# A change to a kernel

A Trainium2 kernel in raw Bass. Each change is traced through the code before it is run; then its result is given, and at the end why.

## The inputs

The reference program's inputs, by name, type and shape:

~~~text
x: float32 [6250, 256]
src: int32 [200000]
dst: int32 [200000]
edge_attr_64: float32 [200000, 64]
edge_weight: float32 [200000]
L0_gnn_weight: float32 [256, 256]
L0_gnn_attn_l: float32 [4, 64]
L0_gnn_attn_r: float32 [4, 64]
L1_gnn_ln_g: float32 [256]
L1_gnn_ln_b: float32 [256]
L1_gnn_Wq: float32 [256, 256]
L1_gnn_bq: float32 [256]
L1_gnn_Wk: float32 [256, 256]
L1_gnn_bk: float32 [256]
L1_gnn_Wv: float32 [256, 256]
L1_gnn_bv: float32 [256]
L1_gnn_Wo: float32 [256, 256]
L1_gnn_bo: float32 [256]
L1_gnn_Wdk: float32 [256, 64]
L1_gnn_bdk: float32 [256]
L1_gnn_Wdv: float32 [256, 64]
L1_gnn_bdv: float32 [256]
~~~

## The kernel

This version passes the check below. Parts that the changes do not touch are left out, as marked.

~~~python
import math
from contextlib import ExitStack
import concourse.bass as bass
from concourse import mybir
P = 128
F32 = mybir.dt.float32
F32R = mybir.dt.float32r
BF16 = mybir.dt.bfloat16
I32 = mybir.dt.int32
U32 = mybir.dt.uint32
ALU = mybir.AluOpType
# ... lines 12 to 18 stand in the diff
HEADS = 4
DH = H // HEADS
R = 64
# ... lines 22 to 26 left out
def gnn_kernel(nc, x, x_turned, src_tiles, dst_tiles, edge_weight_tiles, src_first, dst_first, attr_groups, n_edges,
               weight, attn_l, attn_r, ln_g, ln_b, wqkv_t, bqkv, wo_t, bo, wd_t, bd, out):
    N = x.shape[0]
    BLOCKS = src_tiles.shape[1] // BLOCK_TILES
    TILES = -(-N // P)
    NP = (TILES + 1) * P
    FULL, REST = N // P, N % P
    TAB = H + 2 * HEADS
    SPARE_TILES, SPARE_ROWS = divmod(BLOCKS * BLOCK - n_edges, P)
    assert SPARE_TILES <= BLOCKS
    xt_tab = nc.dram_tensor("xt_tab", (TILES * P, TAB), F32, kind="Internal").ap()
    q_tab = nc.dram_tensor("q_tab", (NP, 2 * H), F32, kind="Internal").ap()
    kv_tab = nc.dram_tensor("kv_tab", (TILES * P, 2 * H), F32, kind="Internal").ap()
    sum_tab = nc.dram_tensor("sum_tab", (NP, H), F32, kind="Internal").ap()
    with ExitStack() as top:
        def keep(name, shape, dt):
            return top.enter_context(nc.sbuf_tensor(name, shape, dt))
        x_sb = keep("x_sb", [P, TILES, H], F32)
        ident = keep("ident", [P, P], F32)
        ident_bf = keep("ident_bf", [P, P], BF16)
        iota = keep("iota", [P, P, GROUP], BF16)
# ... lines 48 to 60 stand in the diff
            whole = [t for t in x_parts[j] if (t + 1) * P <= N]
            if whole:
                sp.dma_start(x_sb[:, whole[0]:whole[-1] + 1, :],
                             x[whole[0] * P:(whole[-1] + 1) * P, :].rearrange("(i p) c -> p i c", p=P)).then_inc(x_landed[j], 16)
            for t in x_parts[j]:
                if t not in whole:
                    sp.dma_start(x_sb[0:N - t * P, t, :], x[t * P:N, :]).then_inc(x_landed[j], 16)
# ... lines 68 to 71 left out
        zeros = keep("zeros", [P, 2 * H], F32)
# ... lines 73 to 80 left out
        with nc.cleanup_on_exit(), ExitStack() as ctx:
            def sb(name, shape, dt):
                return ctx.enter_context(nc.sbuf_tensor(name, shape, dt))
            def psum(name, shape, dt):
                return ctx.enter_context(nc.psum_tensor(name, shape, dt))
            def sem(name):
                return nc.alloc_semaphore(name=name)
# ... lines 88 to 90 left out
            SLOTS = 6
# ... lines 92 to 106 left out
            spread_i = sb("spread_i", [P, BLOCKS], I32)
            further = sb("further", [P, 1], F32)
# ... lines 109 to 116 stand in the diff
            bias_ps = [psum(f"bias_ps{s}", [P, 512], F32) for s in range(2)]
            pad_zero = sem("pad_zero")
            w_landed, ln_landed, dst_landed, dist_landed, bias_landed, wd_landed, small_landed = (
                sem(n) for n in ("w_landed", "ln_landed", "dst_landed", "dist_landed", "bias_landed", "wd_landed", "small_landed"))
            ident_zero, ident_ready, iota_ready = (sem(n) for n in ("ident_zero", "ident_ready", "iota_ready"))
            w_ready = sem("w_ready")
            dve_step, ends_ready, all_ready, cut_step = (
# ... lines 124 to 130 stand in the diff
            landed = [sem(f"landed{i}") for i in range(len(pieces))]
            PAIRS = range(0, TILES, 2)
            LOTS = LOT // 2
            X_FIRST = 4
            stored = [sem(f"stored{j}") for j in range(LOTS)]
            projected, projected_copied = sem("projected"), sem("projected_copied")
            with nc.Block() as block:
                @block.sync
                def _(sp):
                    sp.dma_start(w_ext[:, :, 0:H], weight.rearrange("(k p) n -> p k n", p=P)).then_inc(w_landed, 16)
                    sp.dma_start(attn[:, 0, :], attn_l.rearrange("h d -> (h d)").partition_broadcast(P)).then_inc(w_landed, 16)
                    sp.dma_start(attn[:, 1, :], attn_r.rearrange("h d -> (h d)").partition_broadcast(P)).then_inc(w_landed, 16)
                    sp.dma_start(ln_cols[:, 0, :], ln_g).then_inc(ln_landed, 16)
                    sp.dma_start(ln_cols[:, 1, :], ln_b).then_inc(ln_landed, 16)
                    sp.wait_ge(zero_ready, 1)
                    sp.dma_start(q_tab[TILES * P:NP, :], zeros[:]).then_inc(zeroed, 16)
                    for i, first in enumerate(PAIRS):
                        n = min(2, TILES - first)
                        sp.wait_ge(projected_copied, first + n)
                        span = slice(first * P, (first + n) * P)
                        lot = slice(first % LOT, first % LOT + n)
                        sp.dma_start(xt_tab[span, :].rearrange("(i p) c -> p i c", p=P), xt_out[:, lot, :]).then_inc(stored[i % LOTS], 16)
                        if i == 1:
                            sp.dma_start(dst_i[:], dst_tiles).then_inc(dst_landed, 16)
                        if i == 3:
                            sp.dma_start(dist[:], edge_weight_tiles).then_inc(dist_landed, 16)
                        if i == 5:
                            sp.dma_start(wqkv[:], wqkv_t.rearrange("(k p) n -> p k n", p=P)).then_inc(bias_landed, 16)
                            sp.dma_start(bqkv_rep[:], bqkv.partition_broadcast(P)).then_inc(bias_landed, 16)
                    for j in range(X_FIRST):
                        load_x(sp, j)
                    for j in range(LOTS):
                        sp.wait_ge(stored[j], 16 * len(range(j, len(PAIRS), LOTS)))
                    sp.wait_ge(zeroed, 16)
                @block.gpsimd
                def _(pool):
                    nc.gpsimd.memset(ident[:], 0.0).then_inc(ident_zero, 1)
                    pool.wait_ge(ident_zero, 1)
                    nc.gpsimd.affine_select(out=ident[:], in_=ident[:], compare_op=ALU.not_equal, fill=1.0,
                                            base=0, pattern=[[-1, P]], channel_multiplier=1).then_inc(ident_ready, 1)
# ... lines 171 to 176 stand in the diff
                                            base=0, pattern=[[-1, P]], channel_multiplier=1).then_inc(ident_ready, 1)
                    nc.gpsimd.iota(iota_i[:], pattern=[[1, P]], base=0, channel_multiplier=0).then_inc(iota_ready, 1)
# ... lines 179 to 182 left out
                    pool.dma_start(bd_raw[64:65, :], bd.unsqueeze(0)).then_inc(wd_landed, 16)
                    pool.dma_start(bd_raw[96:97, :], bd.unsqueeze(0)).then_inc(wd_landed, 16)
# ... lines 185 to 197 stand in the diff
                        if i == 1:
                            act.wait_ge(w_landed, 48)
                        first, end = part[0] * P, min((part[-1] + 1) * P, N)
                        act.dma_start(x_t[:, :, first:end], x_turned[:, first:end].rearrange("(k p) n -> p k n", p=P)).then_inc(landed[i], 16)
                    nc.scalar.preload_act_table(ACT.Sin)
                    def copy_projected(t):
                        act.wait_ge(projected, t + 1)
                        if t >= LOT:
                            act.wait_ge(stored[t % LOT // 2], 16 * (t // LOT))
                        nc.scalar.copy(xt_out[:, t % LOT, :], xt_ps[:, t % SLOTS, 0:TAB]).then_inc(projected_copied, 1)
                    def round_weights():
                        act.wait_ge(wd_landed, 64)
                        nc.scalar.copy(wd_hi_lo[:], wd_raw[:]).then_inc(wd_rounded, 1)
                        nc.scalar.copy(wd_bias[0:R, :], wd_raw[0:R, :]).then_inc(wd_rounded, 1)
                        nc.scalar.copy(wd_bias[R:P, :], bd_raw[R:P, :]).then_inc(wd_rounded, 1)
                    def sine():
                        act.wait_ge(angle_ready, 1)
                        nc.scalar.activation(dist[:], wrapped[:], ACT.Sin, bias=half_pi[:], scale=-math.pi / CUTOFF).then_inc(sine_ready, 1)
                    for t in range(TILES):
                        copy_projected(t)
                        if t == TILES // 2:
                            round_weights()
                        if t == TILES - 5:
                            sine()
                @block.tensor
                def _(pe):
                    def bias_products():
                        pe.wait_ge(b_ready, 1)
                        pe.wait_ge(bias_landed, 32)
                        for part, (a, b) in enumerate(((0, 512), (512, 768))):
                            for k in range(2):
                                last = nc.tensor.matmul(bias_ps[part][:, 0:b - a], b_wide[:, k, :], wqkv[:, k, a:b], start=(k == 0), stop=(k == 1))
                            last.then_inc(bias_done, 1)
                    pe.wait_ge(w_ready, 1)
                    for t in range(TILES):
                        if t == 0 or piece_of[t] != piece_of[t - 1]:
                            pe.wait_ge(landed[piece_of[t]], 16)
                        if t == FULL:
                            pe.wait_ge(pad_zero, 1)
                        if t >= SLOTS:
                            pe.wait_ge(projected_copied, t - SLOTS + 1)
                        for k in range(2):
                            last = nc.tensor.matmul(xt_ps[:, t % SLOTS, 0:TAB], x_t[:, k, t * P:(t + 1) * P], w_ext[:, k, :], start=(k == 0), stop=(k == 1))
                        last.then_inc(projected, 1)
                        if t == 32:
                            bias_products()
                @block.vector
                def _(dve):
                    count = [0]
                    def then(ins):
                        count[0] += 1
# ... lines 249 to 256 stand in the diff
                    for a in range(2):
                        last = nc.vector.tensor_tensor(w_attn[:, a, :, :], w_ext[:, :, 0:H], attn[:, a, :].unsqueeze(1).broadcast_to([P, 2, H]), ALU.mult)
                    then(last)
                    for a in range(2):
                        last = nc.vector.tensor_reduce(w_ext[:, :, H + a * HEADS:H + (a + 1) * HEADS],
# ... lines 262 to 266 left out
                    nc.vector.tensor_copy(b_wide[:], ln_apart[:].unsqueeze(2).broadcast_to([P, 2, P])).then_inc(b_ready, 1)
# ... lines 268 to 278 left out
                    nc.vector.tensor_reduce(ends[:, 1, :], by_block, AX.X, ALU.max).then_inc(ends_ready, 1)
                    then(nc.vector.tensor_reduce(ends[:, 0, :], by_block, AX.X, ALU.min))
                    nc.vector.tensor_scalar(ends[:, 0, :], ends[:, 0, :], -1.0, None, ALU.mult).then_inc(ends_ready, 1)
# ... lines 282 to 292 left out
                    then(nc.vector.scalar_tensor_tensor(out=wrapped[:], in0=wrapped[:], scalar=-2 * CUTOFF, in1=dist[:], op0=ALU.mult, op1=ALU.add))
                    then(nc.vector.scalar_tensor_tensor(out=wrapped[:], in0=wrapped[:], scalar=-1.0, in1=wrapped[:], op0=ALU.mult, op1=ALU.max))
                    then(nc.vector.tensor_scalar(wrapped[:], wrapped[:], -CUTOFF, None, ALU.add))
                    nc.vector.scalar_tensor_tensor(out=wrapped[:], in0=wrapped[:], scalar=-1.0, in1=wrapped[:], op0=ALU.mult, op1=ALU.max).then_inc(angle_ready, 1)
                    dve.wait_ge(small_landed, 16 * 4)
# ... lines 298 to 303 stand in the diff
                                                        op0=ALU.mult, op1=ALU.add))
                    for k in range(2):
                        nc.vector.scalar_tensor_tensor(out=wqkv[:, k, :], in0=wqkv[:, k, :], scalar=ln_cols[:, 0, k:k + 1], in1=every_row[:],
                                                       op0=ALU.mult, op1=ALU.add)
# ... lines 308 to 323 left out
                    nc.vector.tensor_tensor(wd_hi_lo[R:P, :], wd_raw[R:P, :], wd_hi_lo[R:P, :], ALU.subtract)
                    nc.vector.tensor_tensor(wd_bias[96:97, :], bd_raw[96:97, :], wd_bias[96:97, :], ALU.subtract)
                    dve.wait_ge(sine_ready, 1)
                    then(nc.vector.tensor_scalar(dist[:], dist[:], -0.5, 0.5, ALU.mult, ALU.add))
# ... lines 328 to 340 stand in the diff
    def sb(self, name, shape, dt):
        return self.ctx.enter_context(self.nc.sbuf_tensor(self.prefix + name, shape, dt))
    def psum(self, name, shape, dt):
        return self.ctx.enter_context(self.nc.psum_tensor(self.prefix + name, shape, dt))
    def sem(self, name):
        return self.nc.alloc_semaphore(name=self.prefix + name)
# ... lines 347 to 353 stand in the diff
    by_scores = xt_tab.rearrange("r (a b) -> (r a) b", b=2 * HEADS)
    C = 5
    HEAD = (2, 3, 3, 4)
    EARLY = len(HEAD)
    LATER, LAST = divmod(TILES - sum(HEAD), C)
    SIZES = HEAD + (C,) * LATER + ((LAST,) if LAST else ())
    CHUNKS = len(SIZES)
    STARTS = [sum(SIZES[:g]) for g in range(CHUNKS)]
    assert sum(SIZES) == TILES
    CHUNK_OF = [g for g in range(CHUNKS) for _ in range(SIZES[g])]
    RING = 2 * C
    DST_RING = 3 * C
    OUT = 6
    SLOTS = 3
    with nc.cleanup_on_exit(), ExitStack() as ctx:
        scope = Scope(nc, ctx, "l0_")
        sb, psum, sem, sems = scope.sb, scope.psum, scope.sem, scope.sems
        by_src = sb("by_src", [P, TILES, 2 * HEADS], F32)
        by_dst = sb("by_dst", [P, DST_RING, TAB], F32)
        score = sb("score", [P, 2, C, HEADS], F32)
        leaky = sb("leaky", [P, 2, C, HEADS], F32)
        top_score = sb("top_score", [P, 2, C], F32)
        prob = sb("prob", [P, 2, C, HEADS], F32)
        total = sb("total", [P, 2, C], F32)
# ... lines 378 to 384 stand in the diff
        padded_var = sb("padded_var", [P, CHUNKS, C], F32)
        unit_var = sb("unit_var", [P, CHUNKS, C], F32)
        padded_unit = sb("padded_unit", [P, CHUNKS, C], F32)
# ... lines 388 to 394 stand in the diff
        kv_out = sb("kv_out", [P, OUT, 2 * H], F32)
        ones = sb("ones", [P, 1], F32)
        turned_ps = psum("turned_ps", [P, 2, 512], F32)
        q_ps = psum("q_ps", [P, SLOTS, 512], F32)
        kv_ps = psum("kv_ps", [P, SLOTS, 2 * H], F32)
# ... lines 400 to 407 stand in the diff
        turned, turned_copied, q_done, kv_done, q_high, q_low, kv_copied = (
# ... lines 409 to 416 stand in the diff
            return slice(t * P, (t + 1) * P)
        zeroed = sem("zeroed")
        blank = [range(a, min(a + 2, TILES + 1)) for a in range(0, TILES + 1, 2)]
        def x_loads(j):
            return len({(t + 1) * P <= N for t in x_parts[j]})
# ... lines 422 to 432 stand in the diff
                                                bass.IndirectOffsetOnAxis(ap=score_idx[:, t:t + 1], axis=0)).then_inc(src_landed[g], 16)
                    for t in chunk(g):
                        if t >= DST_RING:
# ... lines 436 to 448 stand in the diff
                for t in range(TILES):
                    if t % 3 == 0 and X_FIRST + 1 + t // 3 < len(x_parts):
                        load_x(sp, X_FIRST + 1 + t // 3)
                    sp.wait_ge(kv_copied, t + 1)
                    sp.dma_start(kv_tab[rows(t), :], kv_out[:, t % OUT, :]).then_inc(kv_stored[t % OUT], 16)
                    sp.wait_ge(q_low, t + 1)
                    sp.dma_start(q_tab[rows(t), :], q_out[:, t % OUT, :].bitcast(F32)).then_inc(q_stored[t % OUT], 16)
                    if t + len(blank) >= TILES:
                        part = blank[t + len(blank) - TILES]
                        sp.dma_start(sum_tab[part[0] * P:(part[-1] + 1) * P, :].rearrange("(i p) c -> p i c", p=P),
                                     zeros[:, 0:H].unsqueeze(1).broadcast_to([P, len(part), H])).then_inc(zeroed, 16)
                for s in range(OUT):
                    sp.wait_ge(q_stored[s], 16 * len(range(s, TILES, OUT)))
                    sp.wait_ge(kv_stored[s], 16 * len(range(s, TILES, OUT)))
                sp.wait_ge(zeroed, 16 * len(blank))
            @block.tensor
            def _(pe):
                def turn_tile(t):
                    pe.wait_ge(normed_ready, t + 1)
                    if t >= 2:
                        pe.wait_ge(turned_copied, t - 1)
                    for k in range(2):
                        last = nc.tensor.transpose(turned_ps[:, t % 2, k * P:(k + 1) * P], normed[:, t % RING, k * P:(k + 1) * P], ident[:])
                    last.then_inc(turned, 1)
                for t in range(TILES):
                    if t in (0, SIZES[0]):
                        turn_tile(t)
                        turn_tile(t + 1)
                    if SIZES[0] <= t and t + 2 < TILES:
                        turn_tile(t + 2)
                    pe.wait_ge(turned_copied, t + 1)
                    if t >= SLOTS:
                        pe.wait_ge(q_low, t - SLOTS + 1)
                    for k in range(2):
                        last = nc.tensor.matmul(q_ps[:, t % SLOTS, 0:H], normed_t[:, t % SLOTS, k * P:(k + 1) * P], wqkv[:, k, 0:H],
                                                start=(k == 0), stop=(k == 1))
                    last.then_inc(q_done, 1)
                    if t >= SLOTS:
                        pe.wait_ge(kv_copied, t - SLOTS + 1)
                    for k in range(2):
                        last = nc.tensor.matmul(kv_ps[:, t % SLOTS, :], normed_t[:, t % SLOTS, k * P:(k + 1) * P], wqkv[:, k, H:3 * H],
                                                start=(k == 0), stop=(k == 1))
                    last.then_inc(kv_done, 1)
            @block.scalar
            def _(act):
                def copy_turned(t):
# ... lines 495 to 497 left out
                    nc.scalar.activation(normed_t[:, t % SLOTS, :], turned_ps[:, t % 2, 0:H], ACT.Identity, bias=ones[:]).then_inc(turned_copied, 1)
                def round_q(t):
# ... lines 500 to 502 left out
                    nc.scalar.copy(q_out[:, t % OUT, 0:H], q_ps[:, t % SLOTS, 0:H]).then_inc(q_high, 1)
                def copy_kv(t):
# ... lines 505 to 507 left out
                    nc.scalar.copy(kv_out[:, t % OUT, :], kv_ps[:, t % SLOTS, :]).then_inc(kv_copied, 1)
# ... lines 509 to 519 left out
                def root(g):
                    act.wait_ge(inverse_ready, g + 1)
                    nc.scalar.activation(rstd[:, g, :, 0:SIZES[g]], inverse[:, g, :, 0:SIZES[g]], ACT.Sqrt).then_inc(rstd_ready, 1)
                def second_norm(g, i):
                    t = STARTS[g] + i
                    if i == 0:
                        act.wait_ge(shift_ready, g + 1)
# ... lines 527 to 533 stand in the diff
                    if g == 0:
                        probabilities(0)
                    for t in leaving[0:2]:
# ... lines 537 to 555 left out
            def _(dve):
                def low_q(t):
                    if 0 <= t < TILES:
# ... lines 559 to 561 left out
                        nc.vector.tensor_tensor(q_out[:, t % OUT, H:2 * H], q_ps[:, t % SLOTS, 0:H], q_out[:, t % OUT, 0:H], ALU.subtract).then_inc(q_low, 1)
# ... lines 563 to 565 left out
                def scores(g):
# ... lines 567 to 580 left out
                    nc.vector.scalar_tensor_tensor(out=leaky[:, s, 0:n, :], in0=score[:, s, 0:n, :], scalar=SLOPE, in1=score[:, s, 0:n, :],
                                                   op0=ALU.mult, op1=ALU.max).then_inc(leaked, 1)
                def centre(g):
                    s, n = g % 2, SIZES[g]
                    dve.wait_ge(leaked, g + 1)
                    nc.vector.tensor_reduce(top_score[:, s, 0:n], leaky[:, s, 0:n, :], AX.X, ALU.max).then_inc(topped, 1)
                    dve.wait_ge(topped, g + 1)
                    nc.vector.tensor_tensor(score[:, s, 0:n, :], leaky[:, s, 0:n, :], top_score[:, s, 0:n].unsqueeze(2).broadcast_to([P, n, HEADS]),
                                            ALU.subtract).then_inc(centred, 1)
                def alphas(g):
                    s, n = g % 2, SIZES[g]
                    dve.wait_ge(exped, g + 1)
                    nc.vector.tensor_reduce(total[:, s, 0:n], prob[:, s, 0:n, :], AX.X, ALU.add).then_inc(totalled, 1)
                    dve.wait_ge(totalled, g + 1)
                    nc.vector.reciprocal(inverted_total[:, s, 0:n], total[:, s, 0:n]).then_inc(inverted, 1)
                    dve.wait_ge(inverted, g + 1)
                    nc.vector.tensor_tensor(alpha[:, s, 0:n, :], prob[:, s, 0:n, :], inverted_total[:, s, 0:n].unsqueeze(2).broadcast_to([P, n, HEADS]),
# ... lines 598 to 604 stand in the diff
                                dve.wait_ge(alpha_ready, g + 1)
                            nc.vector.tensor_tensor(weighed[:, t % 3, :].rearrange("p (h d) -> p h d", h=HEADS),
                                                    by_dst[:, t % DST_RING, 0:H].rearrange("p (h d) -> p h d", h=HEADS),
                                                    alpha[:, g % 2, i, :].unsqueeze(2).broadcast_to([P, HEADS, DH]), ALU.mult).then_inc(weighed_ready, 1)
# ... lines 609 to 636 stand in the diff
                            centre(g + 1)
                    last.then_inc(var_ready, 1)
                def invert(g):
                    n = SIZES[g]
                    dve.wait_ge(var_ready, g + 1)
                    nc.vector.tensor_scalar(padded_var[:, g, 0:n], mean_var[:, g, 0:n, 1], EPS, None, ALU.add).then_inc(padded, 1)
# ... lines 643 to 645 left out
                    nc.vector.tensor_tensor(unit_var[:, g, 0:n], mean_var[:, g, 0:n, 1], inverse[:, g, 0, 0:n], ALU.mult).then_inc(unit_ready, 1)
                    dve.wait_ge(unit_ready, g + 1)
                    nc.vector.tensor_scalar(padded_unit[:, g, 0:n], unit_var[:, g, 0:n], EPS, None, ALU.add).then_inc(unit_padded, 1)
                    dve.wait_ge(unit_padded, g + 1)
                    nc.vector.reciprocal(unit_inverse[:, g, 0:n], padded_unit[:, g, 0:n]).then_inc(unit_inverted, 1)
                    dve.wait_ge(unit_inverted, g + 1)
                    nc.vector.tensor_tensor(inverse[:, g, 1, 0:n], inverse[:, g, 0, 0:n], unit_inverse[:, g, 0:n], ALU.mult).then_inc(inverse_ready, 1)
# ... lines 653 to 664 stand in the diff
                    leaving = list(chunk(g - 1))
                    if g == 0:
# ... lines 667 to 669 left out
                    late = leaving[4:]
# ... lines 671 to 708 left out
def edge_stage(nc, shared):
    ident_bf, iota, steps, src_tiles, dst_f, cut, window_f, walk, total, pairs_of_visits, wd_hi_lo, wd_bias = (
        shared[n] for n in ("ident_bf", "iota", "steps", "src_tiles", "dst_f", "cut", "window_f", "walk", "total", "pairs_of_visits", "wd_hi_lo", "wd_bias"))
    q_tab, kv_tab, sum_tab, attr_groups, NP, N, BLOCKS = (
        shared[n] for n in ("q_tab", "kv_tab", "sum_tab", "attr_groups", "NP", "N", "BLOCKS"))
# ... lines 714 to 716 left out
    with nc.cleanup_on_exit(), ExitStack() as ctx:
        scope = Scope(nc, ctx, "e_")
        sb, psum, sem, sems = scope.sb, scope.psum, scope.sem, scope.sems
# ... lines 720 to 739 left out
        high_ready, low_ready, hot_ready, turned, hot_t_ready = (
            sems(n, GROUPS) for n in ("high_ready", "low_ready", "hot_ready", "turned", "hot_t_ready"))
        gate_done, silu_ready, q_done, gated_ready, dotted, weighed_ready = (
# ... lines 743 to 763 left out
        with nc.Block() as block:
            @block.sync
            def _(sp):
# ... lines 767 to 790 left out
                def rows_of(register):
                    row = nc.s_assert_within(sp.snap(register), 0, NP - P,
# ... lines 793 to 825 left out
            def _(pool):
# ... lines 827 to 862 left out
            def _(pe):
# ... lines 864 to 927 left out
            def _(act):
# ... lines 929 to 990 left out
            def _(dve):
# ... lines 992 to 1048 left out
                with dve.Fori(0, BLOCKS) as t:
                    n = visits(dve, t)
                    with dve.Fori(0, n) as r:
                        for c in range(GROUPS):
# ... lines 1053 to 1055 left out
                            if c == 0:
                                dve.wait_ge(hot_ready[GROUPS - 1], visit.prev)
                                nc.vector.tensor_scalar(place[:], dst_f[:, bass.ds(t * BLOCK_TILES, BLOCK_TILES)], window_f[:, bass.ds(t, 1)],
                                                        steps[:, bass.ds(r, 1)], ALU.subtract, ALU.subtract).then_inc(place_ready, 1)
# ... lines 1060 to 1075 left out
                for c in range(GROUPS - 1):
# ... lines 1077 to 1082 left out
                                dve.sem_inc(gated_ready[i][p], 1)
                        dot_rows(c, 0)
                        dot_rows(c, 1)
# ... lines 1086 to 1093 stand in the diff
    NORM_LAG = 4
    def cut_up(sizes):
        parts, at = [], 0
        while at < COUNT:
# ... lines 1098 to 1108 left out
    with nc.cleanup_on_exit(), ExitStack() as ctx:
        scope = Scope(nc, ctx, "o_")
        sb, psum, sem, sems = scope.sb, scope.psum, scope.sem, scope.sems
        sums = sb("sums", [P, COUNT, H], F32)
        sums_t = sb("sums_t", [P, SLOTS, 2 * P], F32)
        stats = sb("stats", [P, COUNT, 6], F32)
        mean_var = sb("mean_var", [P, COUNT, 2], F32)
        eps = sb("eps", [P, 1], F32)
        spread_of = sb("spread_of", [P, COUNT], F32)
        rstd = sb("rstd", [P, COUNT], F32)
        shift = sb("shift", [P, COUNT], F32)
# ... lines 1120 to 1126 stand in the diff
            sem(n) for n in ("eps_ready", "var_ready", "root_ready", "rstd_ready", "shift_ready"))
        def span(part):
            return slice(part[0], part[-1] + 1)
        with nc.Block() as block:
            @block.sync
            def _(sp):
                for i, part in enumerate(pieces):
                    sp.dma_start(sums[:, span(part), :],
                                 sum_tab[part[0] * P:(part[-1] + 1) * P, :].rearrange("(i p) c -> p i c", p=P)).then_inc(landed[i], 16)
                for t in range(COUNT):
                    rows = min(P, N - t * P)
# ... lines 1138 to 1154 stand in the diff
                    if t in (part[0] for part in pieces):
                        pe.wait_ge(landed[piece_of[t]], 16)
                    if t >= 2:
                        pe.wait_ge(turned_copied, t - 1)
                    for k in range(2):
                        last = nc.tensor.transpose(turned_ps[:, t % 2, k * P:(k + 1) * P], sums[:, t, k * P:(k + 1) * P], ident[:])
                    last.then_inc(turned, 1)
                turn_tile(0)
                turn_tile(1)
                for t in range(COUNT):
                    if t + 2 < COUNT:
                        turn_tile(t + 2)
# ... lines 1167 to 1175 stand in the diff
                def copy_turned(t):
                    act.wait_ge(turned, t + 1)
                    if t >= SLOTS:
                        act.wait_ge(done, t - SLOTS + 1)
                    nc.scalar.copy(sums_t[:, t % SLOTS, :], turned_ps[:, t % 2, 0:H]).then_inc(turned_copied, 1)
                def root(g):
# ... lines 1182 to 1184 left out
                    nc.scalar.activation(spread_of[:, span(chunks[g])], mean_var[:, span(chunks[g]), 1], ACT.Sqrt, bias=eps[:]).then_inc(root_ready, 1)
                def norm(g, t):
                    if t == chunks[g][0]:
                        act.wait_ge(shift_ready, g + 1)
                    nc.scalar.activation(sums[:, t, :], x_sb[:, t, :], ACT.Identity, bias=shift[:, t:t + 1],
                                         scale=rstd[:, t:t + 1]).then_inc(result_ready, 1)
# ... lines 1191 to 1201 left out
                    norm(g, t)
            @block.vector
# ... lines 1204 to 1211 stand in the diff
                    nc.vector.bn_stats(stats[:, t, :], x_sb[:, t, :]).then_inc(stat_ready, 1)
                def gather_stats(g, t):
                    dve.wait_ge(stat_ready, t + 1)
                    last = nc.vector.bn_aggr(mean_var[:, t, :], stats[:, t, :])
                    if t == chunks[g][-1]:
                        last.then_inc(var_ready, 1)
                def shifts(g):
                    cols = span(chunks[g])
                    dve.wait_ge(root_ready, g + 1)
                    nc.vector.reciprocal(rstd[:, cols], spread_of[:, cols]).then_inc(rstd_ready, 1)
                    dve.wait_ge(rstd_ready, g + 1)
                    nc.vector.scalar_tensor_tensor(out=shift[:, cols], in0=mean_var[:, cols, 0], scalar=-1.0, in1=rstd[:, cols],
                                                   op0=ALU.mult, op1=ALU.mult).then_inc(shift_ready, 1)
# ... lines 1225 to 1284 left out
~~~

## The check

Each version is built for the chip and then run in the instruction-level simulator with its race detector on. The run must end, and the outputs must be finite and agree with the reference within bounds. A version can fail by a data race, a semaphore race, a deadlock, NaN or inf, wrong values, a read of memory that it has not written, or a refusal by the build. The simulator fills memory that was never written with NaN and refuses most reads of bytes that still belong to an earlier tile.

## Change 1, to the kernel above

~~~diff
--- before.py
+++ after.py
@@ -12,7 +12,6 @@
 ACT = mybir.ActivationFunctionType
 AX = mybir.AxisListType
 EPS = 1e-5
-BIASED = 12
 SLOPE = 0.01
 CUTOFF = 5.0
 H = 256
@@ -48,13 +47,13 @@
         steps = keep("steps", [P, 64], F32)
         wqkv = keep("wqkv", [P, 2, 3 * H], F32)
         wo = keep("wo", [P, 2, H], F32)
-        bo_rep = keep("bo_rep", [P, H], F32)
-        bo_half = keep("bo_half", [P, H], F32)
+        bo_parts = keep("bo_parts", [P, H], BF16)
+        ones_bf = keep("ones_bf", [P, P], BF16)
         dst_f = keep("dst_f", [P, BLOCKS * BLOCK_TILES], F32)
         cut = keep("cut", [P, BLOCKS * BLOCK_TILES], F32)
         first_idx = keep("first_idx", [P, 2, TILES], I32)
         score_idx = keep("score_idx", [P, TILES], I32)
-        early_norm = keep("early_norm", [P, 2, BIASED], F32)
+        twice_rstd = keep("twice_rstd", [P, TILES], F32)
         x_parts = [range(a, min(a + 5, TILES)) for a in range(0, TILES, 5)]
         x_landed = [nc.alloc_semaphore(name=f"x_landed{j}") for j in range(len(x_parts))]
         def load_x(sp, j):
@@ -109,8 +108,8 @@
             iota_i = sb("iota_i", [P, P], I32)
             steps_i = sb("steps_i", [P, 64], I32)
             half_pi = sb("half_pi", [P, 1], F32)
-            half_one = sb("half_one", [P, 1], F32)
-            no_shift = sb("no_shift", [P, 1], F32)
+            bo_rest = sb("bo_rest", [P, H], F32)
+            bo_piece = sb("bo_piece", [P, H], BF16)
             wd_raw = sb("wd_raw", [P, 2 * H], F32)
             bd_raw = sb("bd_raw", [P, 2 * H], F32)
             xt_ps = psum("xt_ps", [P, SLOTS, 512], F32)
@@ -124,7 +123,6 @@
                 sem(n) for n in ("dve_step", "ends_ready", "all_ready", "cut_step"))
             b_ready, bias_done, bias_used, wd_rounded = (
                 sem(n) for n in ("b_ready", "bias_done", "bias_used", "wd_rounded"))
-            half_ready = sem("half_ready")
             score_idx_ready = sem("score_idx_ready")
             zero_ready, zeroed, low_zero = sem("zero_ready"), sem("zeroed"), sem("low_zero")
             angle_ready, sine_ready, bd_zero = sem("angle_ready"), sem("sine_ready"), sem("bd_zero")
@@ -171,6 +169,7 @@
                     if REST:
                         nc.gpsimd.memset(x_sb[:, FULL, :], 0.0)
                         nc.gpsimd.memset(x_t[:, :, N:TILES * P], 0.0).then_inc(pad_zero, 1)
+                    nc.gpsimd.memset(ones_bf[:], 1.0)
                     nc.gpsimd.memset(ident_bf[:], 0.0).then_inc(ident_zero, 1)
                     pool.wait_ge(ident_zero, 2)
                     nc.gpsimd.affine_select(out=ident_bf[:], in_=ident_bf[:], compare_op=ALU.not_equal, fill=1.0,
@@ -185,13 +184,10 @@
                     pool.dma_start(first_idx[:, 0, :], src_first).then_inc(small_landed, 16)
                     pool.dma_start(first_idx[:, 1, :], dst_first).then_inc(small_landed, 16)
                     pool.dma_start(wo[:], wo_t.rearrange("(k p) n -> p k n", p=P)).then_inc(small_landed, 16)
-                    pool.dma_start(bo_rep[:], bo.partition_broadcast(P)).then_inc(small_landed, 16)
+                    pool.dma_start(bo_rest[:], bo.partition_broadcast(P)).then_inc(small_landed, 16)
                     pool.wait_ge(ends_ready, 2)
                     nc.gpsimd.partition_all_reduce(all_ends[:].rearrange("p a b -> p (a b)"), ends[:].rearrange("p a b -> p (a b)"),
                                                    P, bass.bass_isa.ReduceOp.max).then_inc(all_ready, 1)
-                    pool.wait_ge(small_landed, 16 * 4)
-                    nc.gpsimd.tensor_scalar(bo_half[:], bo_rep[:], half_one[:], no_shift[:], ALU.mult, ALU.add).then_inc(half_ready, 1)
-                    pool.wait_ge(half_ready, 1)
                 @block.scalar
                 def _(act):
                     for i, part in enumerate(pieces):
@@ -249,8 +245,7 @@
                         ins.then_inc(dve_step, 1)
                         dve.wait_ge(dve_step, count[0])
                     nc.vector.memset(half_pi[:], math.pi / 2)
-                    nc.vector.memset(half_one[:], 0.5)
-                    nc.vector.memset(no_shift[:], 0.0)
+                    nc.vector.memset(bo_parts[:], 0.0)
                     nc.vector.memset(bd_raw[:], 0.0).then_inc(bd_zero, 1)
                     nc.vector.memset(zeros[:], 0.0).then_inc(zero_ready, 1)
                     dve.wait_ge(w_landed, 48)
@@ -298,6 +293,10 @@
                     nc.vector.tensor_scalar(score_idx[:], first_idx[:, 0, :], float(TAB // (2 * HEADS)), float(H // (2 * HEADS)),
                                             ALU.mult, ALU.add).then_inc(score_idx_ready, 1)
                     dve.wait_ge(score_idx_ready, 1)
+                    for row in (0, 32, 64):
+                        then(nc.vector.tensor_copy(bo_piece[:], bo_rest[:]))
+                        nc.vector.tensor_copy(bo_parts[row:row + 1, :], bo_piece[row:row + 1, :])
+                        then(nc.vector.tensor_tensor(bo_rest[:], bo_rest[:], bo_piece[:], ALU.subtract))
                     dve.wait_ge(bias_done, 2)
                     nc.vector.scalar_tensor_tensor(out=every_row[:, 0:512], in0=bqkv_rep[:, 0:512], scalar=1.0 / H, in1=bias_ps[0][:], op0=ALU.mult, op1=ALU.add)
                     then(nc.vector.scalar_tensor_tensor(out=every_row[:, 512:768], in0=bqkv_rep[:, 512:768], scalar=1.0 / H, in1=bias_ps[1][:, 0:256],
@@ -328,13 +327,13 @@
                     nc.vector.tensor_tensor(cut[:], cut[:], dist[:], ALU.mult)
         layer0(nc, dict(
             x_sb=x_sb, ident=ident, wqkv=wqkv, first_idx=first_idx, score_idx=score_idx,
-            early_norm=early_norm, x_parts=x_parts, x_landed=x_landed, load_x=load_x, X_FIRST=X_FIRST, N=N, xt_tab=xt_tab, q_tab=q_tab, kv_tab=kv_tab, sum_tab=sum_tab, zeros=zeros, TILES=TILES, TAB=TAB))
+            twice_rstd=twice_rstd, x_parts=x_parts, x_landed=x_landed, load_x=load_x, X_FIRST=X_FIRST, N=N, xt_tab=xt_tab, q_tab=q_tab, kv_tab=kv_tab, sum_tab=sum_tab, zeros=zeros, TILES=TILES, TAB=TAB))
         edge_stage(nc, dict(
             ident_bf=ident_bf, iota=iota, steps=steps, src_tiles=src_tiles, dst_f=dst_f, cut=cut, window_f=window_f, walk=walk, total=total, pairs_of_visits=pairs_of_visits,
             wd_hi_lo=wd_hi_lo, wd_bias=wd_bias, q_tab=q_tab, kv_tab=kv_tab, sum_tab=sum_tab, attr_groups=attr_groups,
             high=high, low=low, q_win=q_win, hot=hot, hot_t=hot_t, weighed_hot=weighed_hot, NP=NP, N=N, BLOCKS=BLOCKS))
         output_stage(nc, dict(
-            x_sb=x_sb, ident=ident, wo=wo, bo_half=bo_half, early_norm=early_norm, sum_tab=sum_tab, out=out, N=N))
+            x_sb=x_sb, ident=ident, wo=wo, bo_parts=bo_parts, ones_bf=ones_bf, twice_rstd=twice_rstd, sum_tab=sum_tab, out=out, N=N))
 class Scope:
     def __init__(self, nc, ctx, prefix):
         self.nc, self.ctx, self.prefix = nc, ctx, prefix
@@ -347,7 +346,7 @@
     def sems(self, name, n):
         return [self.sem(f"{name}{j}") for j in range(n)]
 def layer0(nc, shared):
-    x_sb, ident, wqkv, first_idx, score_idx, early_norm = (shared[n] for n in ("x_sb", "ident", "wqkv", "first_idx", "score_idx", "early_norm"))
+    x_sb, ident, wqkv, first_idx, score_idx, twice_rstd = (shared[n] for n in ("x_sb", "ident", "wqkv", "first_idx", "score_idx", "twice_rstd"))
     x_parts, x_landed, load_x, X_FIRST, N = (shared[n] for n in ("x_parts", "x_landed", "load_x", "X_FIRST", "N"))
     xt_tab, q_tab, kv_tab, sum_tab, zeros, TILES, TAB = (
         shared[n] for n in ("xt_tab", "q_tab", "kv_tab", "sum_tab", "zeros", "TILES", "TAB"))
@@ -378,7 +377,6 @@
         inverted_total = sb("inverted_total", [P, 2, C], F32)
         alpha = sb("alpha", [P, 2, C, HEADS], F32)
         weighed = sb("weighed", [P, 3, H], F32)
-        halved = sb("halved", [P, 3, 2 * DH], F32)
         mixed = sb("mixed", [P, 3, DH], F32)
         stats = sb("stats", [P, RING, 6], F32)
         mean_var = sb("mean_var", [P, CHUNKS, C, 2], F32)
@@ -388,7 +386,7 @@
         unit_inverse = sb("unit_inverse", [P, CHUNKS, C], F32)
         inverse = sb("inverse", [P, CHUNKS, 2, C], F32)
         rstd = sb("rstd", [P, CHUNKS, 2, C], F32)
-        shift = sb("shift", [P, CHUNKS, 2, C], F32)
+        shift = sb("shift", [P, CHUNKS, C], F32)
         normed = sb("normed", [P, RING, H], F32)
         normed_t = sb("normed_t", [P, SLOTS, 2 * P], F32)
         q_out = sb("q_out", [P, OUT, 2 * H], F32R)
@@ -400,8 +398,8 @@
         src_landed, dst_landed = sems("src_landed", CHUNKS), sems("dst_landed", CHUNKS)
         scored, leaked, topped, centred, exped, totalled, inverted, alpha_ready = (
             sem(n) for n in ("scored", "leaked", "topped", "centred", "exped", "totalled", "inverted", "alpha_ready"))
-        weighed_ready, halved_ready, mixed_ready, sum_ready, x1_ready, normed_ready = (
-            sem(n) for n in ("weighed", "halved", "mixed", "sum", "x1", "normed_ready"))
+        weighed_ready, mixed_ready, sum_ready, normed_ready = (
+            sem(n) for n in ("weighed", "mixed", "sum", "normed_ready"))
         stat_ready, var_ready, padded, first_inverse, unit_ready, unit_padded, unit_inverted, inverse_ready, rstd_ready, shift_ready = (
             sem(n) for n in ("stat", "var_ready", "padded", "first_inverse", "unit_ready", "unit_padded", "unit_inverted", "inverse_ready",
                              "rstd_ready", "shift_ready"))
@@ -409,8 +407,6 @@
             sem(n) for n in ("turned", "turned_copied", "q_done", "kv_done", "q_high", "q_low", "kv_copied"))
         q_stored, kv_stored = sems("q_stored", OUT), sems("kv_stored", OUT)
         ones_ready = sem("ones_ready")
-        assert STARTS[EARLY] == BIASED
-        BETWEEN = range(TILES - 23, TILES, 2)
         def chunk(g):
             return range(STARTS[g], STARTS[g] + SIZES[g]) if 0 <= g < CHUNKS else range(0)
         def rows(t):
@@ -422,11 +418,6 @@
         with nc.Block() as block:
             @block.gpsimd
             def _(pool):
-                def first_norm(u):
-                    g, i = CHUNK_OF[u], u - STARTS[CHUNK_OF[u]]
-                    pool.wait_ge(normed_ready, u + 1)
-                    nc.gpsimd.tensor_scalar(x_sb[:, u, :], x_sb[:, u, :], rstd[:, g, 0, i:i + 1], shift[:, g, 0, i:i + 1],
-                                            ALU.mult, ALU.add).then_inc(x1_ready, 1)
                 for g in range(CHUNKS):
                     for t in chunk(g):
                         pool.indirect_dma_start(by_src[:, t, :], None, by_scores,
@@ -436,13 +427,6 @@
                             pool.wait_ge(weighed_ready, t - DST_RING + 1)
                         pool.indirect_dma_start(by_dst[:, t % DST_RING, :], None, xt_tab,
                                                 bass.IndirectOffsetOnAxis(ap=first_idx[:, 1, t:t + 1], axis=0)).then_inc(dst_landed[g], 16)
-                        if t in BETWEEN:
-                            first_norm(BIASED + BETWEEN.index(t))
-                late = range(BIASED + len(BETWEEN), TILES)
-                for i, u in enumerate(late):
-                    pool.wait_ge(weighed_ready, TILES - DST_RING + (i + 1) * DST_RING // len(late))
-                    first_norm(u)
-                pool.wait_ge(x1_ready, TILES - BIASED)
             @block.sync
             def _(sp):
                 load_x(sp, X_FIRST)
@@ -527,7 +511,7 @@
                     if t >= RING:
                         act.wait_ge(turned, t - RING + 1)
                     nc.scalar.activation(normed[:, t % RING, :], x_sb[:, t, :], ACT.Identity,
-                                         bias=shift[:, g, 1, i:i + 1], scale=rstd[:, g, 1, i:i + 1]).then_inc(normed_ready, 1)
+                                         bias=shift[:, g, i:i + 1], scale=rstd[:, g, 1, i:i + 1]).then_inc(normed_ready, 1)
                 act.wait_ge(ones_ready, 1)
                 for g in range(CHUNKS + 1):
                     leaving = list(chunk(g - 1))
@@ -598,7 +582,7 @@
                                             ALU.mult).then_inc(alpha_ready, 1)
                 def mix(g, meanwhile):
                     n = SIZES[g]
-                    for i in range(n + 5):
+                    for i in range(n + 4):
                         if i < n:
                             t = STARTS[g] + i
                             if i == 0:
@@ -609,28 +593,24 @@
                         if 0 <= i - 1 < n:
                             t = STARTS[g] + i - 1
                             dve.wait_ge(weighed_ready, t + 1)
-                            nc.vector.tensor_tensor(halved[:, t % 3, :], weighed[:, t % 3, 0:2 * DH], weighed[:, t % 3, 2 * DH:], ALU.add).then_inc(halved_ready, 1)
+                            nc.vector.tensor_reduce(mixed[:, t % 3, :], weighed[:, t % 3, :].rearrange("p (h d) -> p d h", h=HEADS), AX.X, ALU.add).then_inc(mixed_ready, 1)
                         if 0 <= i - 2 < n:
                             t = STARTS[g] + i - 2
-                            dve.wait_ge(halved_ready, t + 1)
-                            nc.vector.tensor_tensor(mixed[:, t % 3, :], halved[:, t % 3, 0:DH], halved[:, t % 3, DH:], ALU.add).then_inc(mixed_ready, 1)
-                        if 0 <= i - 3 < n:
-                            t = STARTS[g] + i - 3
                             dve.wait_ge(mixed_ready, t + 1)
                             if t % 5 == 0:
                                 dve.wait_ge(x_landed[t // 5], 16 * x_loads(t // 5))
                             nc.vector.tensor_tensor(x_sb[:, t, :].rearrange("p (h d) -> p h d", h=HEADS),
                                                     x_sb[:, t, :].rearrange("p (h d) -> p h d", h=HEADS),
                                                     mixed[:, t % 3, :].unsqueeze(1).broadcast_to([P, HEADS, DH]), ALU.add).then_inc(sum_ready, 1)
+                        if 0 <= i - 3 < n:
+                            t = STARTS[g] + i - 3
+                            dve.wait_ge(sum_ready, t + 1)
+                            nc.vector.bn_stats(stats[:, t % RING, :], x_sb[:, t, :]).then_inc(stat_ready, 1)
                         if 0 <= i - 4 < n:
                             t = STARTS[g] + i - 4
-                            dve.wait_ge(sum_ready, t + 1)
-                            nc.vector.bn_stats(stats[:, t % RING, :], x_sb[:, t, :]).then_inc(stat_ready, 1)
-                        if 0 <= i - 5 < n:
-                            t = STARTS[g] + i - 5
                             dve.wait_ge(stat_ready, t + 1)
-                            last = nc.vector.bn_aggr(mean_var[:, g, i - 5, :], stats[:, t % RING, :])
-                        if i in (2, 6):
+                            last = nc.vector.bn_aggr(mean_var[:, g, i - 4, :], stats[:, t % RING, :])
+                        if i in (2, 5):
                             queries(meanwhile[i // 4:i // 4 + 1])
                         if i == min(4, n) and EARLY <= g and g + 1 < CHUNKS:
                             scores(g + 1)
@@ -653,12 +633,9 @@
                 def shifts(g):
                     n = SIZES[g]
                     dve.wait_ge(rstd_ready, g + 1)
-                    nc.vector.scalar_tensor_tensor(out=shift[:, g, :, 0:n], in0=mean_var[:, g, 0:n, 0].unsqueeze(1).broadcast_to([P, 2, n]), scalar=-1.0,
-                                                   in1=rstd[:, g, :, 0:n], op0=ALU.mult, op1=ALU.mult).then_inc(shift_ready, 1)
-                    if g < EARLY:
-                        nc.vector.tensor_copy(early_norm[:, 0, STARTS[g]:STARTS[g] + n], rstd[:, g, 0, 0:n])
-                        dve.wait_ge(shift_ready, g + 1)
-                        nc.vector.tensor_copy(early_norm[:, 1, STARTS[g]:STARTS[g] + n], shift[:, g, 0, 0:n])
+                    nc.vector.scalar_tensor_tensor(out=shift[:, g, 0:n], in0=mean_var[:, g, 0:n, 0], scalar=-1.0,
+                                                   in1=rstd[:, g, 1, 0:n], op0=ALU.mult, op1=ALU.mult).then_inc(shift_ready, 1)
+                    nc.vector.tensor_scalar(twice_rstd[:, STARTS[g]:STARTS[g] + n], rstd[:, g, 0, 0:n], 2.0, None, ALU.mult)
                 nc.vector.memset(ones[:], 1.0).then_inc(ones_ready, 1)
                 late = []
                 for g in range(CHUNKS + 1):
@@ -1086,8 +1063,8 @@
                     attend(c)
                 take_sums()
 def output_stage(nc, shared):
-    x_sb, ident, wo, bo_half, early_norm, sum_tab, out, N = (
-        shared[n] for n in ("x_sb", "ident", "wo", "bo_half", "early_norm", "sum_tab", "out", "N"))
+    x_sb, ident, wo, bo_parts, ones_bf, twice_rstd, sum_tab, out, N = (
+        shared[n] for n in ("x_sb", "ident", "wo", "bo_parts", "ones_bf", "twice_rstd", "sum_tab", "out", "N"))
     COUNT = -(-N // P)
     SLOTS = 3
     C = 6
@@ -1120,7 +1097,6 @@
         turned_ps = psum("turned_ps", [P, 2, 512], F32)
         out_ps = psum("out_ps", [P, SLOTS, 512], F32)
         landed, stored = sems("landed", len(pieces)), sem("stored")
-        rest_ready, x1_ready = sem("rest_ready"), sem("x1_ready")
         turned, turned_copied, done, sum_ready, stat_ready, result_ready = (
             sem(n) for n in ("turned", "turned_copied", "done", "sum_ready", "stat_ready", "result_ready"))
         eps_ready, var_ready, root_ready, rstd_ready, shift_ready = (
@@ -1138,17 +1114,6 @@
                     sp.wait_ge(result_ready, t + 1)
                     sp.dma_start(out[t * P:t * P + rows, :], sums[0:rows, t, :]).then_inc(stored, 16)
                 sp.wait_ge(stored, 16 * COUNT)
-            @block.gpsimd
-            def _(pool):
-                for t in range(BIASED):
-                    nc.gpsimd.tensor_scalar(x_sb[:, t, :], x_sb[:, t, :], early_norm[:, 0, t:t + 1], early_norm[:, 1, t:t + 1],
-                                            ALU.mult, ALU.add).then_inc(x1_ready, 1)
-                for t in range(COUNT):
-                    if t >= BIASED:
-                        pool.wait_ge(turned, t - BIASED + 1)
-                    else:
-                        pool.wait_ge(x1_ready, t + 1)
-                    nc.gpsimd.tensor_tensor(x_sb[:, t, :], x_sb[:, t, :], bo_half[:], ALU.add).then_inc(rest_ready, 1)
             @block.tensor
             def _(pe):
                 def turn_tile(t):
@@ -1167,9 +1132,10 @@
                     pe.wait_ge(turned_copied, t + 1)
                     if t >= SLOTS:
                         pe.wait_ge(sum_ready, t - SLOTS + 1)
+                    nc.tensor.matmul(out_ps[:, t % SLOTS, 0:H], ones_bf[:], bo_parts[:], start=True, stop=False)
                     for k in range(2):
                         last = nc.tensor.matmul(out_ps[:, t % SLOTS, 0:H], sums_t[:, t % SLOTS, k * P:(k + 1) * P], wo[:, k, :],
-                                                start=(k == 0), stop=(k == 1))
+                                                start=False, stop=(k == 1))
                     last.then_inc(done, 1)
             @block.scalar
             def _(act):
@@ -1204,8 +1170,7 @@
             def _(dve):
                 def add_rest(t):
                     dve.wait_ge(done, t + 1)
-                    dve.wait_ge(rest_ready, t + 1)
-                    nc.vector.scalar_tensor_tensor(out=x_sb[:, t, :], in0=x_sb[:, t, :], scalar=2.0, in1=out_ps[:, t % SLOTS, 0:H],
+                    nc.vector.scalar_tensor_tensor(out=x_sb[:, t, :], in0=x_sb[:, t, :], scalar=twice_rstd[:, t:t + 1], in1=out_ps[:, t % SLOTS, 0:H],
                                                    op0=ALU.mult, op1=ALU.add).then_inc(sum_ready, 1)
                 def spread(t):
                     dve.wait_ge(sum_ready, t + 1)
~~~

### Trace

1. The diff, in order.
 - `BIASED` is dropped.
 - `bo_rep`, `bo_half` and `early_norm` become `bo_parts` (BF16), `ones_bf` (BF16) and `twice_rstd` [P, TILES].
 - Setup scratch `half_one`, `no_shift` becomes `bo_rest` (F32), `bo_piece` (BF16). `half_ready` goes.
 - Pool gains a memset of `ones_bf`, loads `bo` into `bo_rest`, and loses the halving and its waits.
 - DVE memsets `bo_parts` and gains a three-pass split loop.
 - Layer 0: `halved` goes, `shift` loses one axis, semaphores `halved` and `x1` go, Pool's `first_norm` goes, the mix pipeline is one stage shorter, `shifts` writes `twice_rstd`.
 - Output: the Pool block goes, PE gains a bias matmul per tile, `add_rest` takes a pointer scalar.

2. Algebra. Before, Pool made x1 = x·r + s per row, then x1 + bo/2, and DVE made 2·(x1 + bo/2) + product. Now DVE makes x·(2r) + (bo + product). The difference is 2s, where s = -mean·r is one number per row. Does it reach the output? `add_rest` feeds `bn_stats(stats[:, t, :], x_sb[:, t, :])` over the row, and `norm` applies `rstd` and `shift`, so a row constant is subtracted with the mean and leaves the variance alone. The missing term cancels.

3. Is r the right entry? `inverse[:, g, 0]` is the first inverse; `inverse[:, g, 1]` is its product with `unit_inverse`. `root` takes the square root of both. `twice_rstd` reads `rstd[:, g, 0, 0:n]`, the first norm's factor; `shift` uses entry 1, with which `second_norm` also scales. Both match. `shift[:, g, i:i + 1]` is [P, 1], legal as a bias pointer.

4. Split of `bo`. `dve.wait_ge(small_landed, 16 * 4)` stands before the loop, and four DMAs increment that semaphore: `src_first`, `dst_first`, `wo`, `bo_rest`. 64 therefore means all have landed.
 - Row 0: `bo_piece` = bf16(bo), waited by `then`; row 0 of `bo_parts` is copied; `bo_rest` becomes the remainder, waited by `then`.
 - Row 32: the piece is overwritten. Could the unfenced row copy still be reading it? The row copy precedes the subtraction that `then` waits for, and VectorE is strict FIFO, so it is finished.
 - Row 64: the third piece. Three bf16 pieces carry about 24 bits of the fp32 value.
 The row copies start source and destination on the same partition, 0, 32 or 64. The subtraction has two SBUF inputs both starting at partition 0, so the quadrant hazard of the Trainium skill's VectorE page does not arise.

5. Are the other 125 rows of `bo_parts` defined? `nc.vector.memset(bo_parts[:], 0.0)` precedes the memsets of `bd_raw` and `zeros` on DVE, and several `then` waits follow before the split loop. The zero fill lands before the row copies. The last row copy is covered by the last `then`, inside the setup block.

6. `ones_bf`. Its memset carries no increment. Behind it stands the `ident_bf` memset with `ident_zero`, and `pool.wait_ge(ident_zero, 2)`. The Trainium skill's GPSIMD page says an instruction completes when all eight cores are done, and each core takes its queue in order. Count 2 thus implies every core finished `ones_bf`. The reader is PE, in the output stage. That ordering stands.

7. Waits that left Pool's setup. `pool.wait_ge(small_landed, 64)` is gone, but DVE holds the same wait. `half_ready` has neither increment nor wait left in the printed lines. `ends_ready` is still waited at 2. The consumer of `all_ready` is in lines left out.

8. Mix pipeline, n = 5, range(9). i=0: weigh tile 0. i=1: weigh 1, reduce 0. i=2: weigh 2, reduce 1, add 0, then queries. i=3: stats 0. i=4: aggr 0. i=8: aggr 4 into `mean_var[:, g, 4, :]`. All five tiles finish, and the last instruction bound to `last` is that aggregate.
 The reduce input "p d h" is [P, 64, 4], reduced over X to [P, 64], the shape of `mixed[:, t % 3, :]`; it sums the same four heads. Data is fp32.
 Slots: `weighed[t % 3]` is rewritten at relative step t+3, its reader ran at t+1. `mixed[t % 3]` is rewritten at t+4, its reader ran at t+2, and `sum_ready` for that tile is waited at t+3, before the rewrite. No slot is overtaken.

9. Does moving queries from (2, 6) to (2, 5) skip one? For n=2, range(6) still reaches 5, and 5 // 4 = 1 selects the same element. For n=1 the range stops at 4; the old range stopped at 5 without reaching 6, so nothing is newly lost. `scores(g + 1)` at i=4 still stands between the two.

10. Can the earlier `x_landed` wait lock up? At i=2 tile 0 of the chunk may now wait before the query, where it used to wait after it. SP issues part j at loop trip 3(j-5), needing kv and q of tiles below that. Part 5 goes at trip 0. Part 10 (tile 50) needs tiles 0 to 14; DVE by then has served nearly every chunk behind tile 50. Part 6 (tile 30) needs tiles 0 to 2. The gap grows, so no cycle forms.

11. Pool in layer 0. Its remaining wait is `weighed_ready` ≥ t - 14, on DVE's weigh step, unchanged. Removing `first_norm` also removes a writer of `x_sb`, so `second_norm` reads the raw sum with no rival.

12. Last `twice_rstd` write. It has no increment. The last chunk's `shift_ready` lets ACT norm, PE project, and DVE run `low_q`, which sits later on the same FIFO queue and whose `q_low` SP waits for through `q_stored`. So the write, and its read of scoped `rstd`, finish inside the layer. The chunks cover 0 to TILES-1 by `assert sum(SIZES) == TILES`, and COUNT equals TILES.

13. PE in output. The bias matmul follows `pe.wait_ge(sum_ready, t - SLOTS + 1)`: at t=3 it waits for 1, freeing slot 0. It starts with `start=True`, the two k matmuls with `start=False`, all on the same [P, 256] region of one bank. By the PSUM page's rule the first clears the bits over bank and quadrants and overwrites; the next two add. No other group opens in that bank: transposes go to `turned_ps`. bf16 by bf16 gives fp32 output, each operand pair having one dtype. 128 rows of ones against three nonzero rows gives bo in every output row.

14. `add_rest`: SBUF `in0`, SBUF [P, 1] scalar, one PSUM input; legal. `done` counts once per tile on the last matmul, covering the bias product as PE completes in order. `rest_ready` has no printed user left.

15. Space. Layer 0 and output shrink; setup grows by `bo_rest` and `bo_piece`, 1536 bytes, mostly offset by the dropped persistent buffers. The total cannot be formed from the printed lines.

16. Weighing. No fault was found. The riskiest new access is the bias matmul into `out_ps`, closed by the `sum_ready` wait in front and `start=False` behind it; next is `ones_bf`, closed by `pool.wait_ge(ident_zero, 2)`. Residual risk lies in hidden lines and setup space. The forecast is a pass.

Verdict before the run: it passes the check (chance of passing: 87 in 100).

### Result

The version passed the check. It also gave the right result on a Trainium2 chip.

## Why change 1 passed

A near version deadlocked:

~~~text
DeadlockException: Deadlock detected!
simulate(): machine quiescent with 5 timeline(s) still parked — deadlock:
  The program has branches, so an instruction said to be still to come may never run.
  Core 0: SP is stuck at I-1157 (DMACopy, kernel.py:439): l0_q_low (Sem161) is 48 and must be >= 49. Everything found on this core that adds to it has run; DVE I-3268 (TensorTensor, kernel.py:546) is the last in program order.
[cut]
~~~

From that version to this one:

~~~diff
--- before.py
+++ after.py
@@ -611,5 +611,5 @@
                             dve.wait_ge(stat_ready, t + 1)
                             last = nc.vector.bn_aggr(mean_var[:, g, i - 4, :], stats[:, t % RING, :])
-                        if i in (2, 6):
+                        if i in (2, 5):
                             queries(meanwhile[i // 4:i // 4 + 1])
                         if i == min(4, n) and EARLY <= g and g + 1 < CHUNKS:
~~~

The break that the near version shows is in the shortened `mix` loop. Change 1 turns `range(n + 5)` into `range(n + 4)`, and inside that loop `queries` is called only at two fixed values of `i`. For a chunk of two tiles the old loop ran i = 0 to 6, the new one 0 to 5. With `if i in (2, 6):` kept, such a chunk would never reach the second call, `meanwhile[1:2]`. This version has `if i in (2, 5):`; 5 // 4 and 6 // 4 are both 1, so the same element is served, one trip earlier. Chunks of three or more tiles reach either value.

The near version differs in that line alone. Its message has SP stuck with `l0_q_low` at 48, needing 49, and the last DVE increment in program order already run: at least one `low_q` was never issued. That fits TILES = 49: 49 - 12 = 37, seven chunks of 5 and a last of 2. The message names neither the chunk nor TILES, and `HEAD` also begins with a chunk of 2, so the last chunk is only the likely one; `queries` is left out.

The rule comes from the code and the message: a wait for t + 1 needs that many increments to exist. In the kernel before the change `range(n + 5)` reached the 6 for every chunk of two or more tiles. The chip run of this version passed; no chip run of the near version is shown.

The trace in hindsight. Step 9 decided it: "for n=2, range(6) still reaches 5, and 5 // 4 = 1". Recounted, it holds, and the near version's deadlock shows what it protects. Step 10 guesses at "Part 10 (tile 50)"; if TILES is 49, as the message suggests, the parts end at 9. Steps 9, 10 and 12 rest partly on the left-out body of `queries` and on the left-out calls that give `mix` its `meanwhile`. Step 16 ranks the bias matmul as the riskiest new access and leaves out the query trip, where the near version broke. The result settles the doubts over setup space and hidden lines in step 16 for this build; the chip run separately gave the right result.

To carry over. When a software-pipelined loop loses a stage, check every fixed trip number inside it against the new range for the shortest chunk, and count the increments that a skipped call would have made.
